# A change to a kernel

A Trainium2 kernel in raw Bass. Each change is traced through the code before it is run; then its result is given, and at the end why.

## The inputs

From the reference program:

~~~python
kernel_name = 'mk_seq_postln_d1_jaxref_r8_0adee2'
~~~

The reference program's inputs, by name, type and shape:

~~~text
L0_attn_x: float32 [4, 1024, 128]
L0_attn_Wq: float32 [128, 128]
L0_attn_Wk: float32 [128, 128]
L0_attn_Wv: float32 [128, 128]
L0_attn_Wo: float32 [128, 128]
L0_attn_Wg1: float32 [128, 8]
L0_attn_Wg2: float32 [8, 128]
L0_attn_ln_w: float32 [128]
L0_attn_ln_b: float32 [128]
L0_ffn_gate_w: float32 [128, 8]
L0_ffn_Wg: float32 [8, 128, 352]
L0_ffn_Wu: float32 [8, 128, 352]
L0_ffn_Wd: float32 [8, 352, 128]
L0_ffn_Sg: float32 [128, 176]
L0_ffn_Su: float32 [128, 176]
L0_ffn_Sd: float32 [176, 128]
~~~

## The kernel

This version passes the check below. Parts that the changes do not touch are left out, as marked.

~~~python
import math
from contextlib import ExitStack
import numpy as np
import concourse.bass as bass
from concourse import mybir
TOKENS, CH, HEADS, HD = 4096, 128, 16, 8
P = 128
H = P // 2
TILES = TOKENS // P
SEQ = 1024
BATCH_TILES = SEQ // P
EPS = 1e-5
U = 4
EXPERTS, TOP, INNER, SHARED = 8, 2, 352, 176
IC = 3
SC = 2
SLOTS = 2 * P
REGION = TOKENS + SLOTS
SLOT_TILES = (TOP * TOKENS + EXPERTS * (SLOTS - 1)) // SLOTS
DUMMY = SLOT_TILES - TOP * TOKENS // SLOTS
ROW = 132
DEST, WEIGHT = 128, 129
# ... lines 23 to 29 stand in the diff
DEVIATION_CUTS = (0, 2, 4, 6, 7, 8)
DEVIATION_LAG = 1
FINALS_ON_ACT = 6
YROWS = TOP * TOKENS + (EXPERTS + DUMMY) * SLOTS
FAR_BELOW = -3.0e38
def head_of_turned(f):
    p, r, j = f // H, f % H // 32, f % 32 // HD
    return 2 * (4 * r + j) + p
def constants():
    f = np.float32
    d = HD
    inv = (f(1.0) / np.power(f(10000.0), np.arange(0, d, 2, dtype=f) / f(d))).astype(f)
    ang = (np.arange(SEQ, dtype=f)[:, None] * inv[None, :]).astype(f).astype(np.float64)
    cos = np.concatenate([np.cos(ang), np.cos(ang)], -1)
    sin = np.concatenate([-np.sin(ang), np.sin(ang)], -1)
    tab = lambda a: np.tile(a.reshape(BATCH_TILES, P, d).transpose(1, 0, 2), (1, TOKENS // SEQ, 1)).reshape(P, TILES * d)
    row = np.arange(P)
    tri = (row[:, None] % H) <= np.arange(H)[None, :]
    own = head_of_turned(row)[:, None] == (row[None, :] // HD)
    center = 0.5 * (np.eye(P) - 1.0 / P)
    parts = {"cos": tab(cos), "sin": tab(sin), "tri": tri, "own": own, "center": center, "identity": np.eye(P),
             "countdown": np.tile(EXPERTS - np.arange(EXPERTS)[None, :], (P, 1)),
             "first": np.tile(np.arange(EXPERTS)[None, :] * REGION, (P, 1)),
             "row": np.arange(P)[:, None],
             "small": np.tile(np.array([[CH * EPS, EPS, -0.5]]), (P, 1))}
    at, n = {}, 0
    for k, a in parts.items():
        at[k] = (n, a.shape[1]); n += a.shape[1]
    return np.concatenate([np.asarray(a, f) for a in parts.values()], 1), at
def index_constants():
    p = np.arange(P)[:, None, None]
    pairs = (np.arange(TOP)[None, None, :] * TOKENS + np.arange(TILES)[None, :, None] * P + p).reshape(P, -1)
    return pairs.astype(np.int32)
def pad_rows():
    rows = np.zeros(((EXPERTS + DUMMY) * SLOTS, ROW), np.int32)
    rows[:, DEST] = TOP * TOKENS + np.arange(len(rows))
# ... lines 66 to 72 stand in the diff
    f32, f16, i32, u32 = mybir.dt.float32, mybir.dt.float16, mybir.dt.int32, mybir.dt.uint32
    ALU, ACT, AX = mybir.AluOpType, mybir.ActivationFunctionType, mybir.AxisListType
    ctx = ExitStack()
    with ctx:
        sb = lambda n, s, d=f32: ctx.enter_context(nc.sbuf_tensor(n, s, d))
        ps = lambda n, s, d=f32: ctx.enter_context(nc.psum_tensor(n, s, d))
# ... lines 79 to 86 stand in the diff
        w_gate = sb("w_gate", [P, P])
        g1T = sb("g1T", [HD, P])
        g2 = sb("g2", [HD, P])
        ln_w_b = sb("ln_w_b", [P, 2])
        wo = sb("wo", [P, P])
        wo_scaled = sb("wo_scaled", [P, P])
        ones = sb("ones", [P, P])
        ln_b_cols = sb("ln_b_cols", [P, P])
        rhs2 = sb("rhs2", [P, 2 * P])
        bias_row = sb("bias_row", [P, P])
        router_w = sb("router_w", [P, EXPERTS])
        router_w_hi = sb("router_w_hi", [P, EXPERTS], f16)
        router_w_lo = sb("router_w_lo", [P, EXPERTS], f16)
        silu_warm = sb("silu_warm", [P, 1])
        x_sb = sb("x_sb", [P, TILES, P])
        x1_rows = sb("x1_rows", [P, TILES, TOP, ROW])
        x1T = sb("x1T", [P, 2, TOKENS], f16)
# ... lines 104 to 109 left out
        v_rows = sb("v_rows", [P, KR, P])
        v_spread = sb("v_spread", [P, VR, 2, 8, 32])
        masked_energies = sb("masked_energies", [P, 2, 2, 512])
        states = sb("states", [P, 2, 2 * P])
        gate_tanh = sb("gate_tanh", [P, GR, P])
        gated_out = sb("gated_out", [P, 2, P])
        squares_out = sb("squares_out", [P, P])
        stat = sb("stat", [P, 2, 3])
        var_eps = sb("var_eps", [P, 2])
        rstd = sb("rstd", [P, 2, 2])
# ... lines 120 to 126 stand in the diff
        top_score = sb("top_score", [P, R])
        one_hot = sb("one_hot", [P, 2, TOP, R, EXPERTS])
        chosen = sb("chosen", [P, 2, R + 1, EXPERTS], f16)
# ... lines 130 to 136 stand in the diff
        pair_counts = sb("pair_counts", [P, EXPERTS])
        counts_up = sb("counts_up", [P, EXPERTS], i32)
        tiles_int = sb("tiles_int", [P, EXPERTS], i32)
        tile_sums = [sb(f"tile_sums{n}", [P, EXPERTS]) for n in range(4)]
        ended = sb("ended", [P, EXPERTS])
        ended_tiles = sb("ended_tiles", [P, EXPERTS])
        entry = sb("entry", [P, 8])
        tile_entries = sb("tile_entries", [P, 2], i32)
        tile_list = sb("tile_list", [1, 2 * P], i32)
        FFN_LOADS = 16 * (3 + 2 + IC)
        ffn_staged = sb("ffn_staged", [P, EXPERTS, 2, INNER])
        w_hi = sb("w_hi", [P, EXPERTS, 2, IC * P], f16)
        w_lo = sb("w_lo", [P, EXPERTS, 2, IC * P], f16)
# ... lines 150 to 154 left out
        shared_hi = sb("shared_hi", [P, 2, SC * P], f16)
        shared_lo = sb("shared_lo", [P, 2, SC * P], f16)
# ... lines 157 to 165 left out
        slots_T = sb("slots_T", [P, 2, 2, SLOTS], f16)
# ... lines 167 to 170 left out
        y0 = x1_flat[:, 0:TILES * P].rearrange("p (t c) -> p t c", c=P)
        y1 = x1_flat[:, TILES * P:2 * TILES * P].rearrange("p (t c) -> p t c", c=P)
        final_parts = sb("final_parts", [P, TILES, 6])
        final_mean_var = sb("final_mean_var", [P, TILES, 2])
        final_var = sb("final_var", [P, TILES])
        final_inverse = sb("final_inverse", [P, TILES])
        final_shift = sb("final_shift", [P, TILES])
        rows = nc.dram_tensor("rows", [(EXPERTS + 1) * REGION, ROW], f32).ap()
        ydram = nc.dram_tensor("ydram", [YROWS, P], f32).ap()
        b_in = ps("b_in", [P, 512])
        b_turn = ps("b_turn", [P, 1024])
        b_es = ps("b_es", [P, 2, 512])
        b_so = ps("b_so", [P, 1024])
        b_p = ps("b_p", [P, 512])
        state_before, first_half_kv = b_so[:, 384:512], b_so[:, 512:640]
        outT = b_so[:, 640:768]
        gate_ps = b_turn[:, 6 * P:7 * P]
# ... lines 188 to 194 stand in the diff
        y_ps = b_p[:, 0:SLOTS]
        up_banks = [(b_es[:, 0, :], b_es[:, 1, :], b_so[:, 0:512]), (b_turn[:, 0:512], b_turn[:, 512:], b_so[:, 512:])]
        weights_loaded = sem("weights_loaded")
        x_loaded = sem("x_loaded")
        indices_loaded = sem("indices_loaded")
        ffn_loaded = sem("ffn_loaded")
        warm_zeroed = sem("warm_zeroed")
        setup_act = sem("setup_act")
        setup_products = sem("setup_products")
        setup_dve = sem("setup_dve")
# ... lines 205 to 221 left out
        gated = sem("gated")
        bank_p_written = sem("bank_p_written")
        squares_summed = sem("squares_summed")
        var_eps_done = sem("var_eps_done")
        powers_done = sem("powers_done")
        x_biased = sem("x_biased")
        x_summed = sem("x_summed")
        x1_stats = sem("x1_stats")
        x1_moments = sem("x1_moments")
        x1_shift_done = sem("x1_shift_done")
# ... lines 232 to 245 stand in the diff
        table_made = sem("table_made")
        table_loaded = sem("table_loaded")
        fill_rows_stored = sem("fill_rows_stored")
        dummy_rows_stored = sem("dummy_rows_stored")
        shared_gate_done = sem("shared_gate_done")
        shared_up_done = sem("shared_up_done")
        shared_silu_done = sem("shared_silu_done")
        shared_hidden_done = sem("shared_hidden_done")
        shared_y_done = sem("shared_y_done")
        shared_added = sem("shared_added")
# ... lines 256 to 276 left out
        masked = [sem(f"masked{r}") for r in range(2)]
        slots_loaded = [sem(f"slots_loaded{k}") for k in range(U)]
        rows_scattered = [sem(f"rows_scattered{k}") for k in range(R)]
        yscaled = [sem(f"yscaled{k}") for k in range(U)]
        y_scattered = [sem(f"y_scattered{k}") for k in range(U)]
        results_loaded = [sem(f"results_loaded{k}") for k in range(FINALS)]
        block = ctx.enter_context(nc.Block())
        def tile(t):
            return 0 <= t < TILES
        def quad_routed(s):
            t = s - 5
            return t // R if tile(t) and t % R == R - 1 else None
        def slot_steps(eng, body, n, after, peel):
            for i in range(peel):
                for j in range(U):
                    body(i, j)
            with eng.Fori(peel, n // U) as i:
                for j in range(U):
                    body(i, j)
            for step in range(n // U * U, n + after):
                body(step // U, step % U)
        def exists(t, n=SLOT_TILES):
            return not isinstance(t, int) or 0 <= t < n
        def stage(i, j, lag):
# ... lines 301 to 303 left out
        def _(sp):
# ... lines 305 to 313 left out
            sp.dma_start(rows[EXPERTS * REGION:EXPERTS * REGION + DUMMY * SLOTS, :], pads[EXPERTS * SLOTS:, :]).then_inc(dummy_rows_stored, 16)
# ... lines 315 to 327 left out
            for t in range(XR, TILES):
# ... lines 329 to 333 left out
            for e in range(EXPERTS // 2):
                end = sp.value_load(ends[0:1, e:e + 1], min_val=0, max_val=EXPERTS * REGION)
# ... lines 336 to 339 left out
            for k in range(R):
                sp.wait_ge(rows_scattered[k], 32 * QUADS)
# ... lines 342 to 344 left out
            def load(i, j):
                t = U * i + j
                at = sp.value_load(tile_list[0:1, bass.ds(2 * t, 1)], min_val=0, max_val=EXPERTS * REGION + (DUMMY - 1) * SLOTS)
# ... lines 348 to 356 left out
            for q in range(FINALS):
                for c, dst in enumerate((y0, y1)):
# ... lines 359 to 368 left out
        def _(pe):
            pe.wait_ge(weights_loaded, 128)
            pe.wait_ge(setup_dve, 6)
# ... lines 372 to 385 left out
            def turn(t):
# ... lines 387 to 392 left out
                for j in range(4):
                    nc.tensor.transpose(b_turn[:, j * P:(j + 1) * P], q_spread[:, t % 2, j * P:(j + 1) * P], C("identity"))
                nc.tensor.transpose(b_turn[:, 4 * P:5 * P], roped[:, t % KR, P:2 * P], C("identity"))
                nc.tensor.transpose(b_turn[:, 5 * P:6 * P], roped[:, t % KR, 0:P], C("identity")).then_inc(turned, 1)
# ... lines 397 to 411 left out
            def state(t):
# ... lines 413 to 419 left out
                if t % BATCH_TILES:
                    k = (t - 1) % KR
                    nc.tensor.matmul(state_before, roped[:, k, P:2 * P], v_rows[:, k, :], start=(t % BATCH_TILES == 1), stop=True, skip_group_check=True)
                nc.tensor.matmul(first_half_kv, roped[0:H, t % KR, P:2 * P], v_rows[0:H, t % KR, :], start=True, stop=True).then_inc(states_done, 1)
            def attend(t):
                if not tile(t):
                    return
                pe.wait_ge(states_masked, t + 2 if tile(t + 1) else TILES)
                pe.wait_ge(masked[0], t + 1); pe.wait_ge(masked[1], t + 1)
                first = t % BATCH_TILES == 0
                qT = turns[:, t % TR, 5 * P:6 * P]
                if not first:
                    nc.tensor.matmul(outT, states[:, t % 2, 0:P], qT, start=True, stop=False, skip_group_check=True)
                nc.tensor.matmul(outT[:, H:P], states[:, t % 2, P:2 * P], qT[:, H:P], start=first, stop=False, skip_group_check=True)
                for b in range(2):
                    for c in range(2):
                        for a in range(4):
                            i = 2 * a + b
                            scores = masked_energies[:, t % 2, i // 4, 256 * c + H * (i % 4):256 * c + H * (i % 4) + H]
                            mm = nc.tensor.matmul(outT[32 * a:32 * a + 32, H * c:H * c + H], v_spread[:, t % VR, c, i, :], scores,
                                                  start=False, stop=(b == 1), tile_position=(0, 32 * a), skip_group_check=True)
# ... lines 441 to 456 stand in the diff
                if tile(s - 5):
                    t = s - 5
                    o = logits_ps[:, (t % R) * EXPERTS:(t % R + 1) * EXPERTS]
                    xh, xl = x1T[:, 0, t * P:(t + 1) * P], x1T[:, 1, t * P:(t + 1) * P]
# ... lines 461 to 472 stand in the diff
                if tile(s - 2):
                    pe.wait_ge(gated, s - 1)
                    last = nc.tensor.matmul(projected_out, gated_out[:, s % 2, :], rhs2[:, :], start=True, stop=True)
                last.then_inc(bank_p_written, 1)
            def shared_up(q):
                for c in range(SC):
                    if q:
                        pe.wait_ge(shared_hidden_done, 2 * q - 1 + c)
                    for gu in range(2):
# ... lines 482 to 497 left out
            def shared(q):
                if q == 0:
                    pe.wait_ge(weights_hi_done, 1); pe.wait_ge(weights_lo_done, 1)
                    pe.wait_ge(weights_padded, 4); pe.wait_ge(ffn_loaded, FFN_LOADS)
                    pe.wait_ge(masked[0], TILES); pe.wait_ge(masked[1], TILES)
                    pe.wait_ge(gate_tanh_done, TILES); pe.wait_ge(turns_copied, TILES)
                    pe.wait_ge(v_done, TILES)
                if q < QUADS:
                    pe.wait_ge(x1T_lo_done, R * q + R); pe.wait_ge(x1T_hi_done, R * q + R)
# ... lines 507 to 510 left out
            nc.tensor.matmul(b_p[:, 0:P], C("center"), wo_scaled[:, :], start=True, stop=True)
            nc.tensor.matmul(b_p[:, P:2 * P], g1T[:, :], g2[:, :], start=True, stop=True)
            nc.tensor.matmul(b_p[:, 2 * P:3 * P], ln_b_cols[:, :], wo[:, :], start=True, stop=True).then_inc(setup_products, 1)
            proj(1)
            pe.wait_ge(setup_act, 4)
            turn(0)
            proj(2)
            for s in range(LAST_STEP + 1):
# ... lines 519 to 526 left out
            for q in range(LAST_STEP + 1 - SHARED_FROM, QUADS + 1):
                shared(q)
            pe.wait_ge(table_loaded, 16)
            pe.wait_ge(shared_hidden_done, 2 * QUADS); pe.wait_ge(shared_added, QUADS)
            pe.wait_ge(weights_hi_done, 1 + EXPERTS); pe.wait_ge(weights_lo_done, 1 + EXPERTS)
            pe.wait_ge(rank_read, QUADS)
            def slot_turn(i, j, lag):
# ... lines 534 to 539 left out
                for b in range(2):
                    mm = nc.tensor.transpose(slots_T_ps[:, b * P:(b + 1) * P], slot_rows[:, k, b, 0:P], C("identity"))
# ... lines 542 to 544 left out
            def up(i, j, e):
# ... lines 546 to 571 left out
            def experts(i, j):
                t = U * i + j
                last_owner = owner[j - 1] if j else (expert_of(t - 1) if exists(t - 1) else None)
                if exists(t):
                    owner[j] = expert_of(t)
                    up(i, j, owner[j])
# ... lines 578 to 581 left out
        def _(act):
            act.dma_start(g1T[:, :], Wg1T).then_inc(weights_loaded, 16)
            act.dma_start(g2[:, :], Wg2).then_inc(weights_loaded, 16)
            act.dma_start(half[:, :], halves).then_inc(weights_loaded, 16)
# ... lines 586 to 589 left out
            nc.scalar.activation(rhs2[:, 0:P], C("center"), ACT.Copy).then_inc(setup_act, 1)
# ... lines 591 to 606 left out
            def spread_q(t):
# ... lines 608 to 612 left out
                to = bass.AP(q_spread, offset=(t % 2) * 4 * P, ap=[[2 * 4 * P, P], [32, 4], [P + HD, 4], [1, HD]])
                nc.scalar.activation(to, roped[:, t % KR, 0:P].rearrange("p (g j d) -> p g j d", g=4, j=4), ACT.Copy).then_inc(q_spread_done, 1)
# ... lines 615 to 624 left out
            def x1T_hi(t):
                if not tile(t):
                    return
                nc.scalar.activation(x1T[:, 0, t * P:(t + 1) * P], x1T_ps, ACT.Copy).then_inc(x1T_hi_done, 1)
            def squares(t):
                if not tile(t):
                    return
                if tile(t - 1):
                    act.wait_ge(squares_summed, t)
                if tile(t - 2):
                    act.wait_ge(var_eps_done, t - 1)
                nc.scalar.activation(squares_out[:, :], projected_out[:, 0:P], ACT.Square, accum_out=stat[:, t % 2, 0:1]).then_inc(squares_summed, 1)
            def normalise(t):
# ... lines 638 to 640 left out
                both = x_plus[:, t % 2, :].unsqueeze(1).broadcast_to([P, TOP, P])
                nc.scalar.activation(x1_rows[:, t, :, 0:P], both, ACT.Identity, scale=rstd[:, 1 - t % 2, 1:2], bias=x1_shift[:, t % 2:t % 2 + 1]).then_inc(x1_done, 1)
            def weigh(g):
                act.wait_ge(gap_done, g + 1)
                nc.scalar.activation(gap_tanh[:, :], gap[:, g % 2, :], ACT.Tanh, scale=0.5).then_inc(gap_tanh_done, 1)
                act.wait_ge(gap_tanh_done, g + 1)
                for c in range(TOP):
                    ins = nc.scalar.activation(x1_rows[:, R * g:R * g + R, c, WEIGHT:WEIGHT + 1], gap_tanh[:, :].unsqueeze(2), ACT.Copy,
                                               scale=(0.5, -0.5)[c], bias=0.5)
                ins.then_inc(weighed, 1)
# ... lines 651 to 656 left out
            def shared(q):
                for c in range(SC):
# ... lines 659 to 661 left out
                    elif q == 0 and c == 0:
                        act.wait_ge(attended, TILES)
# ... lines 664 to 667 left out
            nc.scalar.activation(w_gate[:, :], b_p[:, P:2 * P], ACT.Copy).then_inc(setup_act, 1)
            nc.scalar.activation(rhs2[:, P:], b_p[:, 0:P], ACT.Copy, scale=math.sqrt(CH)).then_inc(setup_act, 1)
            nc.scalar.activation(bias_row[:, :], b_p[:, 2 * P:3 * P], ACT.Copy).then_inc(setup_act, 1)
# ... lines 671 to 673 left out
            spread_q(1)
            silu_qk(2); v_copy(2)
            for s in range(LAST_STEP + 1):
                spread_q(s + 2)
                if tile(s - 2) or tile(s - 4):
                    act.wait_ge(bank_p_written, s - 1)
                x1T_hi(s - 4)
                squares(s - 2)
                if tile(s + 3):
                    silu_qk(s + 3)
# ... lines 684 to 691 stand in the diff
                    shared(s - SHARED_FROM)
            act.wait_ge(table_made, 1)
            for e in range(EXPERTS // 2, EXPERTS):
                end = act.value_load(ends[0:1, e:e + 1], min_val=0, max_val=EXPERTS * REGION)
                act.dma_start(rows[bass.ds(end, SLOTS), :], pads[e * SLOTS:(e + 1) * SLOTS, :]).then_inc(fill_rows_stored, 16)
            for q in range(LAST_STEP + 1 - SHARED_FROM, QUADS):
                shared(q)
            def slots_hi(i, j, lag):
                ok, t, k, r = stage(i, j, lag)
                if not ok:
# ... lines 702 to 734 left out
        def _(dve):
            dve.wait_ge(weights_loaded, 128)
            for a in range(2):
                nc.vector.tensor_copy(w_qkv[:, a * P:(a + 1) * P].rearrange("c (p i d) -> c p i d", p=2, d=HD),
                                      w_raw[:, a * P:(a + 1) * P].rearrange("c (i p d) -> c p i d", p=2, d=HD)).then_inc(setup_dve, 1)
            nc.vector.tensor_copy(w_qkv[:, 2 * P:], w_raw[:, 2 * P:]).then_inc(setup_dve, 1)
            nc.vector.tensor_scalar(wo_scaled[:, :], wo[:, :], ln_w_b[:, 0:1], None, ALU.mult).then_inc(setup_dve, 1)
            nc.vector.memset(ones[:, :], 1.0).then_inc(setup_dve, 1)
            dve.wait_ge(setup_dve, 5)
            nc.vector.tensor_scalar(ln_b_cols[:, :], ones[:, :], ln_w_b[:, 1:2], None, ALU.mult).then_inc(setup_dve, 1)
            def rope_cos(t):
# ... lines 746 to 751 left out
                cos = const_sb[:, CONST_AT["cos"][0] + t * HD:CONST_AT["cos"][0] + (t + 1) * HD].unsqueeze(1).broadcast_to([P, 2 * HEADS, HD])
                nc.vector.tensor_tensor(roped[:, t % KR, :].rearrange("p (h d) -> p h d", d=HD),
                                        qk[:, t % KR, :].rearrange("p (h d) -> p h d", d=HD), cos, ALU.mult).then_inc(cos_done, 1)
            def rope_add(t):
# ... lines 756 to 758 left out
                nc.vector.tensor_tensor(roped[:, t % KR, :], roped[:, t % KR, :], turned_qk[:, t % 2, :], ALU.add).then_inc(roped_done, 1)
            def mask(t, r):
# ... lines 761 to 765 left out
                tri = C("tri").unsqueeze(1).broadcast_to([P, 8, H])
                nc.vector.tensor_tensor(masked_energies[:, t % 2, r, :].rearrange("p (b n) -> p b n", n=H),
                                        b_es[:, r, :].rearrange("p (b n) -> p b n", n=H), tri, ALU.mult).then_inc(masked[r], 1)
            def mask_states(t):
# ... lines 770 to 774 left out
                if t % BATCH_TILES:
                    nc.vector.tensor_tensor(states[:, t % 2, :].rearrange("p (a n) -> p a n", a=2), b_so[:, 384:640].rearrange("p (a n) -> p a n", a=2),
                                            C("own").unsqueeze(1).broadcast_to([P, 2, P]), ALU.mult).then_inc(states_masked, 1)
                else:
                    nc.vector.tensor_tensor(states[:, t % 2, P:2 * P], first_half_kv, C("own"), ALU.mult).then_inc(states_masked, 1)
            def gate(t):
# ... lines 781 to 783 left out
                if tile(t - 2):
                    dve.wait_ge(bank_p_written, t - 1)
                nc.vector.scalar_tensor_tensor(out=gated_out[:, t % 2, :], in0=gate_tanh[:, t % GR, :], scalar=1.0, in1=outT,
                                               op0=ALU.add, op1=ALU.mult).then_inc(gated, 1)
            def add_x(t):
# ... lines 789 to 795 left out
                nc.vector.scalar_tensor_tensor(out=x_plus[:, t % 2, :], in0=projected_out[:, P:2 * P], scalar=rstd[:, t % 2, 0:1], in1=x_sb[:, t, :],
                                               op0=ALU.mult, op1=ALU.add).then_inc(x_summed, 1)
            def x1_shifted(t):
# ... lines 799 to 801 left out
                nc.vector.scalar_tensor_tensor(out=x1_shift[:, t % 2:t % 2 + 1], in0=stat[:, 1 - t % 2, 1:2], scalar=-1.0, in1=rstd[:, 1 - t % 2, 1:2],
                                               op0=ALU.mult, op1=ALU.mult).then_inc(x1_shift_done, 1)
# ... lines 804 to 811 left out
                dve.wait_ge(x1_stats, t + 1)
                nc.vector.bn_aggr(stat[:, 1 - t % 2, 1:3], moment_parts[:, t % 2, :]).then_inc(x1_moments, 1)
            def x1T_lo(t):
                if not tile(t):
                    return
                dve.wait_ge(x1T_hi_done, t + 1)
                nc.vector.tensor_tensor(x1T[:, 1, t * P:(t + 1) * P], x1T_ps, x1T[:, 0, t * P:(t + 1) * P], ALU.subtract).then_inc(x1T_lo_done, 1)
            link = [0]
            def route(ins):
# ... lines 821 to 855 stand in the diff
                dve.wait_ge(shared_y_done, q + 1)
                nc.vector.tensor_tensor(x_sb[:, R * q:R * q + R, :], shared_y[q % 2].rearrange("p (t c) -> p t c", t=R), x1_rows[:, R * q:R * q + R, 0, 0:P],
                                        ALU.add).then_inc(shared_added, 1)
            def shared(q):
                if q == 0:
                    dve.wait_ge(attended, TILES); dve.wait_ge(x1_done, TILES - 1)
                for c in range(SC if q < QUADS else 0):
                    dve.wait_ge(shared_up_done, 2 * q + c + 1); dve.wait_ge(shared_silu_done, 2 * q + c + 1)
                    if q >= 2 and c == 0:
                        dve.wait_ge(shared_y_done, q - 1)
                    nc.vector.tensor_tensor(shared_hidden_T[:, q % 2, c, :], shared_silu_T[:, q % 2, c, :],
                                            shared_up_banks[2 + c], ALU.mult).then_inc(shared_hidden_done, 1)
                if q:
                    shared_add(q - 1)
            table_link = [0]
            def table():
                def chain(ins):
# ... lines 873 to 879 stand in the diff
                chain(nc.vector.tensor_scalar(tiles_int[:, :], counts_up[:, :], SLOTS.bit_length() - 1, None, ALU.logical_shift_right))
                chain(nc.vector.tensor_copy(tile_sums[0][:, :], tiles_int[:, :]))
                for n in range(3):
                    d = 1 << n
                    nc.vector.tensor_copy(tile_sums[n + 1][:, 0:d], tile_sums[n][:, 0:d]).then_inc(table_step, 1)
                    table_link[0] += 1
                    chain(nc.vector.tensor_tensor(tile_sums[n + 1][:, d:], tile_sums[n][:, d:], tile_sums[n][:, 0:EXPERTS - d], ALU.add))
                chain(nc.vector.tensor_scalar(ended[:, :], tile_sums[3][:, :], C("row"), None, ALU.is_le))
                chain(nc.vector.tensor_tensor(ended_tiles[:, :], ended[:, :], tile_sums[0][:, :], ALU.mult))
                chain(nc.vector.tensor_reduce(entry[:, 0:1], ended[:, :], AX.X, ALU.add))
                chain(nc.vector.tensor_reduce(entry[:, 1:2], ended_tiles[:, :], AX.X, ALU.add))
                chain(nc.vector.tensor_tensor(entry[:, 2:3], C("row"), entry[:, 1:2], ALU.subtract))
                chain(nc.vector.tensor_scalar(entry[:, 3:4], entry[:, 2:3], float(SLOTS), None, ALU.mult))
                chain(nc.vector.tensor_scalar(entry[:, 4:5], entry[:, 0:1], float(REGION), None, ALU.mult))
                chain(nc.vector.tensor_tensor(entry[:, 5:6], entry[:, 3:4], entry[:, 4:5], ALU.add))
                chain(nc.vector.tensor_scalar(entry[:, 6:7], entry[:, 0:1], float(EXPERTS - 1), None, ALU.min))
                nc.vector.tensor_copy(tile_entries[:, :], entry[:, 5:7]).then_inc(table_made, 1)
# ... lines 897 to 907 stand in the diff
            nc.vector.memset(shared_lo[:, :, SHARED:], 0.0).then_inc(weights_padded, 1)
            dve.wait_ge(indices_loaded, 16); dve.wait_ge(setup_pool, 4)
            nc.vector.tensor_copy(x1_rows[:, :, :, DEST:DEST + 1].bitcast(i32), destinations[:, :].rearrange("p (t c) -> p t c", c=TOP).unsqueeze(3)).then_inc(destinations_set, 1)
            for s in range(LAST_STEP + 1):
                mask_states(s)
                rope_add(s + 2)
                for r in range(2):
                    mask(s, r)
# ... lines 916 to 925 stand in the diff
                gate(s - 1)
                if s == LAST_STEP:
                    table()
                if s >= SHARED_FROM:
                    shared(s - SHARED_FROM)
            for q in range(LAST_STEP + 1 - SHARED_FROM, QUADS + 1):
                shared(q)
            def evac(i, j, lag):
                ok, t, k, r = stage(i, j, lag)
# ... lines 935 to 942 left out
            def hidden(i, j, c):
# ... lines 944 to 947 left out
                ins = nc.vector.tensor_tensor(hidden_T[:, j % 2, c, :], silu_gate[:, j % 2, c, :], up_banks[j % 2][c][:, SLOTS:], ALU.mult)
# ... lines 949 to 956 left out
            def final_scale(n):
                cols = slice(FT * DEVIATION_CUTS[n], FT * DEVIATION_CUTS[n + 1])
                dve.wait_ge(final_recip, n + 1)
                if DEVIATION_CUTS[n] >= FINALS_ON_ACT:
                    for t in range(FT * DEVIATION_CUTS[n], FT * DEVIATION_CUTS[n + 1]):
                        nc.vector.tensor_scalar(x_sb[:, t, :], x_sb[:, t, :], final_mean_var[:, t, 0:1], final_inverse[:, t:t + 1],
                                                ALU.subtract, ALU.mult).then_inc(last_normalised, 1)
                    return
                nc.vector.scalar_tensor_tensor(out=final_shift[:, cols], in0=final_mean_var[:, cols, 0], scalar=-1.0, in1=final_inverse[:, cols],
                                               op0=ALU.mult, op1=ALU.mult).then_inc(final_rstd, 1)
            for q in range(FINALS):
# ... lines 968 to 970 left out
                else:
                    dve.wait_ge(results_loaded[0], 32)
                    nc.vector.tensor_tensor(x_sb[:, a:b, :], x_sb[:, a:b, :], y0[:, a:b, :], ALU.add).then_inc(first_half_added, 1)
                    dve.wait_ge(first_half_added, 1)
                nc.vector.tensor_tensor(x_sb[:, a:b, :], x_sb[:, a:b, :], y1[:, a:b, :], ALU.add).then_inc(second_added, 1)
# ... lines 976 to 985 left out
        def _(pool):
# ... lines 987 to 992 left out
            def rope_sin(t):
# ... lines 994 to 999 left out
                sin = sin.unsqueeze(1).broadcast_to([P, 2 * HEADS, 2, HD // 2])
                swapped = bass.AP(qk, offset=(t % KR) * 2 * P + HD // 2, ap=[[KR * 2 * P, P], [HD, 2 * HEADS], [-(HD // 2), 2], [1, HD // 2]])
                nc.gpsimd.tensor_tensor(turned_qk[:, t % 2, :].rearrange("p (h s d) -> p h s d", s=2, d=HD // 2), swapped, sin, ALU.mult).then_inc(sin_done, 1)
            def powers(s):
                if not (tile(s - 2) or tile(s - 3)):
                    return
                if tile(s - 2):
                    pool.wait_ge(squares_summed, s - 1)
# ... lines 1008 to 1011 left out
                small = C("small")
                nc.gpsimd.tensor_tensor(var_eps[:, :], bass.AP(stat, offset=3 * (s % 2), ap=[[6, P], [2, 2]]), small[:, 0:2], ALU.add).then_inc(var_eps_done, 1)
                pool.wait_ge(var_eps_done, s - 1)
                nc.gpsimd.tensor_tensor(rstd[:, s % 2, :], var_eps[:, :], small[:, 2:3].broadcast_to([P, 2]), ALU.pow).then_inc(powers_done, 1)
# ... lines 1016 to 1020 left out
            def bias(g):
                if g == 0:
                    pool.wait_ge(x_loaded, 64); pool.wait_ge(setup_act, 4)
                xq = x_sb[:, R * g:R * g + R, :]
                nc.gpsimd.tensor_tensor(xq, xq, bias_row[:, :].unsqueeze(1).broadcast_to([P, R, P]), ALU.add).then_inc(x_biased, 1)
# ... lines 1026 to 1033 left out
            ready = []
            for s in range(LAST_STEP + 1):
                first = ready.pop(0) if ready else None
                if first is not None:
                    scatter(first, 0)
                powers(s)
                if first is not None:
                    scatter(first, 1)
                rope_sin(s + 3)
                if s % R == 0 and tile(s):
# ... lines 1044 to 1051 stand in the diff
                pool.wait_ge(table_made, 1); pool.wait_ge(yscaled[j], n)
                for b in range(2):
                    nc.gpsimd.indirect_dma_start(out=ydram, out_offset=bass.IndirectOffsetOnAxis(ap=slot_meta[:, j, b, 0:1].bitcast(u32), axis=0),
                                                 in_=scaled_y[:, j, b, :], in_offset=None).then_inc(y_scattered[j], 16)
            with pool.Fori(1, SLOT_TILES // U + 1) as n:
                for j in range(U):
                    scatter_results(j, n)
            for j in range(SLOT_TILES % U):
                scatter_results(j, SLOT_TILES // U + 1)
            def inverse_deviation(n):
                cols, small = slice(FT * DEVIATION_CUTS[n], FT * DEVIATION_CUTS[n + 1]), C("small")
                width = FT * (DEVIATION_CUTS[n + 1] - DEVIATION_CUTS[n])
                pool.wait_ge(final_moments, FT * DEVIATION_CUTS[n + 1])
                nc.gpsimd.tensor_tensor(final_var[:, cols], final_mean_var[:, cols, 1],
                                        small[:, 1:2].broadcast_to([P, width]), ALU.add).then_inc(final_var_eps, 1)
                pool.wait_ge(final_var_eps, n + 1)
                nc.gpsimd.tensor_tensor(final_inverse[:, cols], final_var[:, cols], small[:, 2:3].broadcast_to([P, width]), ALU.pow).then_inc(final_recip, 1)
            for q in range(1, FINALS):
                a, b = FT * q, FT * (q + 1)
                pool.wait_ge(results_loaded[q], 32)
                nc.gpsimd.tensor_tensor(x_sb[:, a:b, :], x_sb[:, a:b, :], y0[:, a:b, :], ALU.add).then_inc(first_added, 1)
# ... lines 1073 to 1077 left out
def kernel(**inputs):
# ... lines 1079 to 1085 left out
    data = dict(
        x=x, xT=x.T, Wqkv=_np.concatenate([a("Wq"), a("Wk"), a("Wv")], 1), Wg1T=a("Wg1").T, Wg2=a("Wg2"), Wo=a("Wo"),
# ... lines 1088 to 1100 left out
~~~

## The check

Each version is built for the chip and then run in the instruction-level simulator with its race detector on. The run must end, and the outputs must be finite and agree with the reference within bounds. A version can fail by a data race, a semaphore race, a deadlock, NaN or inf, wrong values, a read of memory that it has not written, or a refusal by the build. The simulator fills memory that was never written with NaN and refuses most reads of bytes that still belong to an earlier tile.

## Change 1, to the kernel above

~~~diff
--- before.py
+++ after.py
@@ -23,7 +23,8 @@
 R = 4
 QUADS = TILES // R
 XR, KR, TR, VR, GR = 4, 4, 3, 5, 3
-LAST_STEP = TILES + 5
+SECOND_LAG, RANK_LAG = 1, 2
+LAST_STEP = TILES + 4 + RANK_LAG
 SHARED_FROM = TILES + 1
 SPLIT_FROM = 10
 FINALS, FT = 8, TILES // 8
@@ -66,7 +67,8 @@
     return rows.view(np.float32)
 def half_constants():
     r = np.arange(P)
-    return np.concatenate([np.eye(P), r[:, None] < r[None, :], np.ones((P, P))], 1).astype(np.float16)
+    first = np.where(r[:, None] == 0, np.arange(EXPERTS)[None, :] * REGION, 0)
+    return np.concatenate([r[:, None] < r[None, :], np.ones((P, P)), first], 1).astype(np.float16)
 _, CONST_AT = constants()
 CONST_W = sum(w for _, w in CONST_AT.values())
 def build(nc, x, xT, Wqkv, Wg1T, Wg2, Wo, ln, gate_w, Wg, Wu, Wd, Sgu, Sd, consts, halves, indices, pads, out):
@@ -79,8 +81,8 @@
         sem = lambda n: ctx.enter_context(nc.semaphore(n))
         const_sb = sb("const_sb", [P, CONST_W])
         C = lambda k: const_sb[:, CONST_AT[k][0]:CONST_AT[k][0] + CONST_AT[k][1]]
-        half = sb("half", [P, 3 * P], f16)
-        earlier_tokens, all_ones = half[:, P:2 * P], half[:, 2 * P:]
+        half = sb("half", [P, 2 * P + EXPERTS], f16)
+        earlier_tokens, all_ones, first_places = half[:, 0:P], half[:, P:2 * P], half[:, 2 * P:]
         destinations = sb("destinations", [P, TOP * TILES], i32)
         w_raw = sb("w_raw", [P, 3 * P])
         w_qkv = sb("w_qkv", [P, 3 * P])
@@ -120,7 +122,6 @@
         x1_shift = sb("x1_shift", [P, 2])
         x_plus = sb("x_plus", [P, 2, P])
         moment_parts = sb("moment_parts", [P, 2, 6])
-        logits = sb("logits", [P, R, EXPERTS])
         rest_logits = sb("rest_logits", [P, R, EXPERTS])
         top_logits = sb("top_logits", [P, TOP, R])
         is_top = sb("is_top", [P, R, EXPERTS])
@@ -130,7 +131,6 @@
         gap = sb("gap", [P, 2, R])
         gap_tanh = sb("gap_tanh", [P, R])
         base = sb("base", [P, EXPERTS])
-        expert_places = sb("expert_places", [P, R, EXPERTS])
         picked_places = sb("picked_places", [P, TOP, R, EXPERTS])
         place = sb("place", [P, QUADS, TOP, R], u32)
         ends = sb("ends", [P, EXPERTS], i32)
@@ -188,7 +188,9 @@
         projected_out = b_p[:, 0:2 * P]
         x1T_ps = b_p[:, 2 * P:3 * P]
         logits_ps = b_p[:, 3 * P:3 * P + R * EXPERTS]
-        rank_ps = b_p[:, 3 * P + R * EXPERTS:3 * P + (2 * R + 1) * EXPERTS]
+        rank_ps = b_p[:, 3 * P + R * EXPERTS:3 * P + 2 * R * EXPERTS]
+        ends_ps = b_p[:, 3 * P + 2 * R * EXPERTS:3 * P + (2 * R + 1) * EXPERTS]
+        countdown_ps = b_p[:, 3 * P + (2 * R + 1) * EXPERTS:3 * P + (2 * R + 2) * EXPERTS]
         shared_up_banks = [b_es[:, 0, :], b_es[:, 1, :], b_turn[:, 0:512], b_turn[:, 512:]]
         shared_y = [b_in[:, :], b_so[:, 0:512]]
         slots_T_ps = b_in[:, 0:SLOTS]
@@ -232,14 +234,15 @@
         x1_done = sem("x1_done")
         x1T_hi_done = sem("x1T_hi_done")
         x1T_lo_done = sem("x1T_lo_done")
-        logits_copied = sem("logits_copied")
+        logits_read = sem("logits_read")
+        marks_summed = sem("marks_summed")
+        countdown_set = sem("countdown_set")
         route_step = sem("route_step")
         choice_marked = sem("choice_marked")
         gap_done = sem("gap_done")
         gap_tanh_done = sem("gap_tanh_done")
         weighed = sem("weighed")
         rank_read = sem("rank_read")
-        base_set = sem("base_set")
         placed = sem("placed")
         destinations_set = sem("destinations_set")
         table_step = sem("table_step")
@@ -441,16 +444,16 @@
                 mm.then_inc(attended, 1)
             def bank_p(s):
                 routed = quad_routed(s - 1)
-                if not (tile(s - 2) or tile(s - 5) or routed is not None):
+                if not (tile(s - 2) or tile(s - 5) or quad_routed(s - RANK_LAG) is not None):
                     return
                 if tile(s - 3):
                     pe.wait_ge(x_summed, s - 2)
                 if tile(s - 5):
                     pe.wait_ge(x1T_hi_done, s - 4); pe.wait_ge(x1T_lo_done, s - 4)
                 if routed is not None:
-                    pe.wait_ge(logits_copied, routed + 1)
-                if quad_routed(s - 2) is not None:
-                    pe.wait_ge(rank_read, quad_routed(s - 2) + 1)
+                    pe.wait_ge(logits_read, routed + 1)
+                if quad_routed(s - RANK_LAG - 1) is not None:
+                    pe.wait_ge(rank_read, quad_routed(s - RANK_LAG - 1) + 1)
                 last = None
                 if s == 5:
                     pe.wait_ge(setup_dve, 9)
@@ -461,12 +464,23 @@
                     nc.tensor.matmul(o, xh, router_w_hi[:, :], start=True, stop=False)
                     nc.tensor.matmul(o, xl, router_w_hi[:, :], start=False, stop=False)
                     last = nc.tensor.matmul(o, xh, router_w_lo[:, :], start=False, stop=True)
-                if routed is not None:
-                    pe.wait_ge(choice_marked, routed + 1)
-                    marks = chosen[:, routed % 2, :, :].rearrange("p t e -> p (t e)")
+                ranked = quad_routed(s - RANK_LAG)
+                if ranked is not None:
+                    pe.wait_ge(choice_marked, ranked + 1)
+                    if ranked:
+                        pe.wait_ge(marks_summed, ranked)
+                    marks = chosen[:, ranked % 2, 0:R, :].rearrange("p t e -> p (t e)")
+                    earlier_marks = chosen[:, ranked % 2, R:, :].broadcast_to([P, R, EXPERTS])
                     nc.tensor.matmul(rank_ps, earlier_tokens, marks, start=True, stop=True)
-                    for d in range(1, R + 1):
-                        last = nc.tensor.matmul(rank_ps[:, d * EXPERTS:], all_ones, marks[:, 0:(R + 1 - d) * EXPERTS], start=False, stop=True, skip_group_check=True)
+                    for d in range(1, R):
+                        nc.tensor.matmul(rank_ps[:, d * EXPERTS:], all_ones, marks[:, 0:(R - d) * EXPERTS], start=False, stop=True, skip_group_check=True)
+                    ranks = rank_ps.rearrange("p (t e) -> p t e", e=EXPERTS)
+                    nc.tensor.matmul(ranks, all_ones, first_places.unsqueeze(1).broadcast_to([P, R, EXPERTS]), start=False, stop=True, skip_group_check=True)
+                    last = nc.tensor.matmul(ranks, all_ones, earlier_marks, start=False, stop=True, skip_group_check=True)
+                    if ranked == QUADS - 1:
+                        for t in range(R + 1):
+                            nc.tensor.matmul(ends_ps, all_ones, chosen[:, ranked % 2, t, :], start=(t == 0), stop=False)
+                        last = nc.tensor.matmul(ends_ps, all_ones, first_places, start=False, stop=True)
                 if tile(s - 4):
                     pe.wait_ge(x1_done, s - 3)
                     last = nc.tensor.transpose(x1T_ps, x1_rows[:, s - 4, 0, 0:P], C("identity"))
@@ -684,8 +698,8 @@
                     v_copy(s + 3)
                 turns_copy(s + 1)
                 normalise(s - 3)
-                if quad_routed(s) is not None:
-                    weigh(quad_routed(s))
+                if quad_routed(s - RANK_LAG + 1) is not None:
+                    weigh(quad_routed(s - RANK_LAG + 1))
                 if s >= SPLIT_FROM and (s - SPLIT_FROM) % 2 == 0 and (s - SPLIT_FROM) // 2 <= EXPERTS:
                     split((s - SPLIT_FROM) // 2 - 1)
                 if s >= SHARED_FROM:
@@ -821,35 +835,40 @@
                 link[0] += 1
                 ins.then_inc(route_step, 1)
                 dve.wait_ge(route_step, link[0])
-            def choose(g):
+            wide = lambda a: a.unsqueeze(2).broadcast_to([P, R, EXPERTS])
+            countdown = countdown_ps.unsqueeze(1).broadcast_to([P, R, EXPERTS])
+            logits = logits_ps.rearrange("p (t e) -> p t e", e=EXPERTS)
+            def choose_first(g):
                 dve.wait_ge(bank_p_written, R * g + R - 1 + 5 - 1)
-                nc.vector.tensor_copy(logits[:, :, :].rearrange("p t e -> p (t e)"), logits_ps).then_inc(logits_copied, 1)
-                dve.wait_ge(logits_copied, g + 1)
-                wide = lambda a: a.unsqueeze(2).broadcast_to([P, R, EXPERTS])
-                countdown = C("countdown").unsqueeze(1).broadcast_to([P, R, EXPERTS])
-                for c, scores in enumerate((logits, rest_logits)):
-                    pick = one_hot[:, g % 2, c, :, :]
-                    route(nc.vector.tensor_reduce(top_logits[:, c, :], scores[:, :, :], AX.X, ALU.max))
-                    route(nc.vector.tensor_tensor(is_top[:, :, :], scores[:, :, :], wide(top_logits[:, c, :]), ALU.is_equal))
-                    route(nc.vector.tensor_tensor(is_top[:, :, :], is_top[:, :, :], countdown, ALU.mult))
-                    route(nc.vector.tensor_reduce(top_score[:, :], is_top[:, :, :], AX.X, ALU.max))
-                    route(nc.vector.tensor_tensor(pick, countdown, wide(top_score[:, :]), ALU.is_equal))
-                    if c == 0:
-                        route(nc.vector.scalar_tensor_tensor(out=rest_logits[:, :, :], in0=pick, scalar=FAR_BELOW, in1=logits[:, :, :],
-                                                             op0=ALU.mult, op1=ALU.add))
+                route(nc.vector.tensor_reduce(top_logits[:, 0, :], logits, AX.X, ALU.max))
+                route(nc.vector.tensor_tensor(is_top[:, :, :], logits, wide(top_logits[:, 0, :]), ALU.is_equal))
+                route(nc.vector.tensor_tensor(is_top[:, :, :], is_top[:, :, :], countdown, ALU.mult))
+                route(nc.vector.tensor_reduce(top_score[:, :], is_top[:, :, :], AX.X, ALU.max))
+                route(nc.vector.tensor_tensor(one_hot[:, g % 2, 0, :, :], countdown, wide(top_score[:, :]), ALU.is_equal))
+                nc.vector.scalar_tensor_tensor(out=rest_logits[:, :, :], in0=one_hot[:, g % 2, 0, :, :], scalar=FAR_BELOW, in1=logits,
+                                               op0=ALU.mult, op1=ALU.add).then_inc(logits_read, 1)
+            def choose_second(g):
+                dve.wait_ge(logits_read, g + 1)
+                route(nc.vector.tensor_reduce(top_logits[:, 1, :], rest_logits[:, :, :], AX.X, ALU.max))
+                route(nc.vector.tensor_tensor(is_top[:, :, :], rest_logits[:, :, :], wide(top_logits[:, 1, :]), ALU.is_equal))
+                route(nc.vector.tensor_tensor(is_top[:, :, :], is_top[:, :, :], countdown, ALU.mult))
+                route(nc.vector.tensor_reduce(top_score[:, :], is_top[:, :, :], AX.X, ALU.max))
+                route(nc.vector.tensor_tensor(one_hot[:, g % 2, 1, :, :], countdown, wide(top_score[:, :]), ALU.is_equal))
+            def mark(g):
+                nc.vector.tensor_tensor(chosen[:, g % 2, 0:R, :], one_hot[:, g % 2, 0, :, :], one_hot[:, g % 2, 1, :, :], ALU.add).then_inc(choice_marked, 1)
                 if g >= 2:
                     dve.wait_ge(gap_tanh_done, g - 1)
                 nc.vector.tensor_tensor(gap[:, g % 2, :], top_logits[:, 0, :], top_logits[:, 1, :], ALU.subtract).then_inc(gap_done, 1)
-                nc.vector.tensor_tensor(chosen[:, g % 2, 0:R, :], one_hot[:, g % 2, 0, :, :], one_hot[:, g % 2, 1, :, :], ALU.add).then_inc(choice_marked, 1)
+                if g < QUADS - 1:
+                    dve.wait_ge(choice_marked, g + 1)
+                    with nc.allow_low_precision("whole numbers up to 32, exact in either type"):
+                        nc.vector.tensor_reduce(chosen[:, 1 - g % 2, R, :], chosen[:, g % 2, :, :].rearrange("p t e -> p e t"), AX.X, ALU.add).then_inc(marks_summed, 1)
             def locate(g):
-                dve.wait_ge(bank_p_written, R * g + R - 1 + 5)
-                ranks = rank_ps[:, 0:R * EXPERTS].rearrange("p (t e) -> p t e", e=EXPERTS)
-                if g:
-                    dve.wait_ge(rank_read, g)
-                route(nc.vector.tensor_tensor(expert_places[:, :, :], ranks, base[:, :].unsqueeze(1).broadcast_to([P, R, EXPERTS]), ALU.add))
-                nc.vector.tensor_tensor(base[:, :], rank_ps[:, R * EXPERTS:], base[:, :], ALU.add).then_inc(rank_read, 1)
-                route(nc.vector.tensor_tensor(picked_places[:, :, :, :], one_hot[:, g % 2, :, :, :],
-                                              expert_places[:, :, :].unsqueeze(1).broadcast_to([P, TOP, R, EXPERTS]), ALU.mult))
+                dve.wait_ge(bank_p_written, R * g + R - 1 + 5 + RANK_LAG - 1)
+                nc.vector.tensor_tensor(picked_places[:, :, :, :], one_hot[:, g % 2, :, :, :],
+                                        rank_ps.rearrange("p (t e) -> p t e", e=EXPERTS).unsqueeze(1).broadcast_to([P, TOP, R, EXPERTS]),
+                                        ALU.mult).then_inc(rank_read, 1)
+                dve.wait_ge(rank_read, g + 1)
                 with nc.allow_low_precision("whole numbers below 2^24, exact in either type"):
                     nc.vector.tensor_reduce(place[:, g, :, :], picked_places[:, :, :, :], AX.X, ALU.add).then_inc(placed, 1)
             def shared_add(q):
@@ -873,7 +892,8 @@
                     table_link[0] += 1
                     ins.then_inc(table_step, 1)
                     dve.wait_ge(table_step, table_link[0])
-                dve.wait_ge(rank_read, QUADS)
+                dve.wait_ge(bank_p_written, LAST_STEP - 1)
+                chain(nc.vector.tensor_copy(base[:, :], ends_ps))
                 nc.vector.tensor_copy(ends[:, :], base[:, :]).then_inc(table_made, 1)
                 chain(nc.vector.tensor_tensor(pair_counts[:, :], base[:, :], C("first"), ALU.subtract))
                 chain(nc.vector.tensor_scalar(counts_up[:, :], pair_counts[:, :], float(SLOTS - 1), None, ALU.add))
@@ -897,11 +917,12 @@
             for t in range(2):
                 rope_cos(t); rope_add(t)
             rope_cos(2)
-            nc.vector.tensor_copy(base[:, :], C("first")).then_inc(base_set, 1)
+            dve.wait_ge(setup_act, 4)
+            nc.vector.tensor_copy(countdown_ps, C("countdown")).then_inc(countdown_set, 1)
             nc.vector.tensor_copy(router_w_hi[:, :], router_w[:, :]).then_inc(setup_dve, 1)
-            dve.wait_ge(setup_dve, 7); dve.wait_ge(base_set, 1)
+            dve.wait_ge(setup_dve, 7); dve.wait_ge(countdown_set, 1)
             nc.vector.tensor_tensor(router_w_lo[:, :], router_w[:, :], router_w_hi[:, :], ALU.subtract).then_inc(setup_dve, 1)
-            nc.vector.memset(chosen[:, :, R, :], 0.0).then_inc(setup_dve, 1)
+            nc.vector.memset(chosen[:, :, :, :], 0.0).then_inc(setup_dve, 1)
             nc.vector.memset(w_hi_rows[:, :, INNER:], 0.0).then_inc(weights_padded, 1)
             nc.vector.memset(w_lo_rows[:, :, INNER:], 0.0).then_inc(weights_padded, 1)
             nc.vector.memset(shared_hi[:, :, SHARED:], 0.0).then_inc(weights_padded, 1)
@@ -916,10 +937,16 @@
                 add_x(s - 2)
                 x1_shifted(s - 3)
                 x_stats(s - 2)
-                if quad_routed(s - 1) is not None:
-                    locate(quad_routed(s - 1))
+                if s >= 5:
+                    dve.wait_ge(x1T_hi_done, min(s - 3, TILES)); dve.wait_ge(squares_summed, min(s - 1, TILES))
+                if quad_routed(s - RANK_LAG) is not None:
+                    locate(quad_routed(s - RANK_LAG))
                 if quad_routed(s) is not None:
-                    choose(quad_routed(s))
+                    choose_first(quad_routed(s))
+                if quad_routed(s - SECOND_LAG) is not None:
+                    choose_second(quad_routed(s - SECOND_LAG))
+                if quad_routed(s - RANK_LAG + 1) is not None:
+                    mark(quad_routed(s - RANK_LAG + 1))
                 x1T_lo(s - 4)
                 x_moments(s - 2)
                 rope_cos(s + 3)
@@ -1044,8 +1071,8 @@
                     bias(s // R)
                 if s > SPLIT_FROM and (s - SPLIT_FROM) % 2 == 1 and (s - SPLIT_FROM) // 2 <= EXPERTS:
                     split((s - SPLIT_FROM) // 2 - 1)
-                if quad_routed(s - 1) is not None:
-                    ready += range(R * quad_routed(s - 1), R * quad_routed(s - 1) + R)
+                if quad_routed(s - RANK_LAG) is not None:
+                    ready += range(R * quad_routed(s - RANK_LAG), R * quad_routed(s - RANK_LAG) + R)
             for t in ready:
                 scatter(t, 0); scatter(t, 1)
             def scatter_results(j, n):
~~~

### Trace

1. Hunks in order.
 - Constants: `SECOND_LAG, RANK_LAG = 1, 2`; `LAST_STEP` goes from 37 to 38.
 - `half_constants`: the identity is dropped and an f16 block `first` is added, `[P, 8]`.
 - `half` becomes `[P, 264]`, with slices `earlier_tokens`, `all_ones`, `first_places`.
 - SBUF `logits` and `expert_places` are removed.
 - PSUM `b_p`: `rank_ps` narrows to 32 columns; `ends_ps` and `countdown_ps` are added, 8 columns each.
 - Semaphores: `logits_read`, `marks_summed` and `countdown_set` arrive; `logits_copied` and `base_set` go.
 - PE `bank_p`: new return test, new waits, a longer rank group and an `ends_ps` group for the last quad.
 - ACT: `weigh` moves to lag 1.
 - DVE: `choose` is split into `choose_first`, `choose_second` and `mark`; `locate` is shortened; `table` reads `ends_ps`; setup writes `countdown_ps` and clears all of `chosen`; the loop gets two waits on ACT semaphores.
 - Pool: scatters become ready at lag 2.

2. Columns of `b_p`, 512 fp32 or one bank: logits 384 to 416, rank 416 to 448, ends 448 to 456, countdown 456 to 464. All fit and none overlap. `half` is 128+128+8 = 264 columns, as the concatenation gives. Is `first` exact in f16? REGION = 4096+256 = 4352 = 17·256, and 7·17 = 119 needs 7 bits, so 30464 is exact. Row 0 alone is nonzero, so `all_ones` sums it to e·4352. Closed.

3. Rank arithmetic. The first matmul covers all 32 columns with start=True. For d = 1, 2, 3 the output widths are 24, 16, 8 and `(R - d) * EXPERTS` gives the same. Then come `first_places`, and slot R of `chosen` repeated over four tiles. Slot R for quad g+1 is the reduce over five slots of quad g, the marks plus the earlier sum, at most 32 per partition. For g = 0 slot R is zero from the memset. The values are right.

4. Do the start flags damage a neighbour? The Trainium skill (PSUM page) says `first_mm` clears the bits of the whole bank on the written quadrants, not the data. Each logits group closes within its own `bank_p` call. The rank group ends before `ends_ps` starts with t == 0. No matmul names the countdown columns, so the DVE data stays. No open group loses its bits.

5. Who writes `countdown_ps` before the first read? DVE waits `setup_act` 4, which follows the ACT reads of the three setup products, then copies, then waits `countdown_set` 1. PE next writes `b_p` at s = 2 behind `gated`, a DVE increment that comes later. Ordered.

6. Legality. Each changed DVE operation has one PSUM tensor at most: `is_equal` takes logits with SBUF `top_logits`, and the pick takes countdown with SBUF `top_score`. The scalar form reads `one_hot` from SBUF and logits from PSUM. `locate` reads `rank_ps` with `one_hot`. Both low-precision reduces stand under `allow_low_precision`.

7. Bank conflicts in a middle step, g = 1. `choose_first(1)` at s = 12 waits `bank_p_written` 11. The new waits require `x1T_hi_done` 9 and `squares_summed` 11, so ACT has finished that step's reads of `b_p`. PE's next call, s = 13, waits `x1T_lo_done` 9, which DVE issues after the choice in step 12. `choose_second(1)` at s = 13 lies the same way ahead of s = 14. Near the end, `choose_second(7)` runs at s = 37, and PE's s = 38 group waits `choice_marked` 8 behind it. No overlap.

8. Reuse of `chosen`. `mark(g)` at s = 4g+9 writes slot R of the other buffer, last read by PE's rank of quad g-1. `locate(g-1)` at s = 4g+6 has waited for that matmul. The reduce in `mark(g)` also reads slot R written by `mark(g-1)`, with no direct wait on `marks_summed` by DVE. Many later DVE operations complete and are waited on through `route_step` in between. The skill calls the VectorE queue strict FIFO and says one intervening DVE operation already removes the stale read. That order holds on the chip; how the detector credits it is a small residue.

9. Counts of `bank_p_written`. Each non-returning call gives one increment through `last.then_inc(bank_p_written, 1)`. The first is s = 2, so if no call is skipped, the call at s leaves s-1. `locate(0)` at s = 10 waits 0+3+5+1 = 9, which the call at s = 10 gives. `locate(1)` at s = 14 waits 13. `choose_first(7)` at s = 36 waits 35. These agree as long as every s from 2 runs.

10. Does every s up to 38 run? The return test is now `not (tile(s - 2) or tile(s - 5) or quad_routed(s - RANK_LAG) is not None)`.
 - s = 36: tile(31) is true, so the count is 35.
 - s = 37: tile(35) is false, tile(32) is false, and `quad_routed(35)` has t = 30 with 30 % 4 = 2, so None. The call returns with no increment.
 - s = 38: `quad_routed(36)` has t = 31 and gives 7. The call runs and the count becomes 36.
 Before the change, s = 37 was the last call, kept alive by `routed`, and gave 36, which `locate(7)` then awaited.

11. The final waits. `locate(7)` at s = 38 waits R·7+3+5+2-1 = 37. `table` waits `LAST_STEP - 1` = 37. Only 36 increments come from `bank_p`. Could a later PE increment supply the missing one? PE goes on with `shared`, then stops at `pe.wait_ge(rank_read, QUADS)` before the slot phase. `rank_read` reaches 8 only in `locate(7)`, which is stuck. Some lines of PE's `shared` are left out, but its phase has its own semaphores `shared_gate_done`, `shared_up_done` and `shared_y_done`. An extra increment during setup would break the ACT wait of s-1, which matches the count exactly.

12. The rest of the chain. SP and ACT wait `table_made`, which `table` would raise after its own wait, and Pool waits for `placed` or the table in the same way. DVE cannot move past `locate(7)`, PE runs out of work that can proceed, and every queue stops.

13. Ranking. The missing increment at s = 37 is certain on every schedule, and all earlier steps traced come out ordered and correct. The residue in step 8 is the only earlier candidate, and it is weak. The expected result is a hang in the last DVE step, with `bank_p_written` at 36 and a wait for 37.

Verdict before the run: it deadlocks (chance of passing: 3 in 100).

### Result

The version deadlocked.

~~~text
DeadlockException: Deadlock detected!
simulate(): machine quiescent with 41 timeline(s) still parked — deadlock:
  core 0 I-132: parked on SemWait { wait: SyncWait { sync_type: semaphore, id: 150, ant_name: Some("table_made"), wait_mode: sem_ge_imm, wait_value: Some(1), wait_reg: None }, receive_overhead_ns: 0 }
  core 0 I-2833: parked on SemWait { wait: SyncWait { sync_type: semaphore, id: 157, ant_name: Some("shared_hidden_done"), wait_mode: sem_ge_imm, wait_value: Some(11), wait_reg: None }, receive_overhead_ns: 29 }
  core 0 I-5422: parked on SemWait { wait: SyncWait { sync_type: semaphore, id: 150, ant_name: Some("table_made"), wait_mode: sem_ge_imm, wait_value: Some(1), wait_reg: None }, receive_overhead_ns: 4 }
  core 0 I-7176: parked on SemWait { wait: SyncWait { sync_type: semaphore, id: 126, ant_name: Some("bank_p_written"), wait_mode: sem_ge_imm, wait_value: Some(37), wait_reg: None }, receive_overhead_ns: 7 }
  core 0 I-7178: parked on DeviceAcqu
~~~

## Trying a fix

Steps 9 to 11 found this: the message parks I-7176 on `bank_p_written` at 37, as `locate(7)` asks. `bank_p` skips s = 37, so s = 2 to 36 give 35 and s = 38 gives 36. `table` asks 37 too. Both parked `table_made` waits follow; the message is cut.

~~~diff
--- before.py
+++ after.py
@@ -865,5 +865,5 @@
                         nc.vector.tensor_reduce(chosen[:, 1 - g % 2, R, :], chosen[:, g % 2, :, :].rearrange("p t e -> p e t"), AX.X, ALU.add).then_inc(marks_summed, 1)
             def locate(g):
-                dve.wait_ge(bank_p_written, R * g + R - 1 + 5 + RANK_LAG - 1)
+                dve.wait_ge(bank_p_written, min(R * g + R - 1 + 5 + RANK_LAG - 1, LAST_STEP - 2))
                 nc.vector.tensor_tensor(picked_places[:, :, :, :], one_hot[:, g % 2, :, :, :],
                                         rank_ps.rearrange("p (t e) -> p t e", e=EXPERTS).unsqueeze(1).broadcast_to([P, TOP, R, EXPERTS]),
@@ -893,5 +893,5 @@
                     ins.then_inc(table_step, 1)
                     dve.wait_ge(table_step, table_link[0])
-                dve.wait_ge(bank_p_written, LAST_STEP - 1)
+                dve.wait_ge(bank_p_written, LAST_STEP - 2)
                 chain(nc.vector.tensor_copy(base[:, :], ends_ps))
                 nc.vector.tensor_copy(ends[:, :], base[:, :]).then_inc(table_made, 1)
~~~

Both last waits now ask 36, which only the call at s = 38 supplies, after the rank and `ends_ps` groups. `locate(6)` still asks 33. Forcing a call at s = 37 would find `last` None, as no matmul falls there. The omitted `logits_read` wait of s = 37 is covered by `choice_marked` 8. The risk is a second fault in the table, scatter or slot phases, not reached before; it weighs lightly. Chance of passing: 87 in 100.

The patched version passed the check.

The run confirms both counts of 36 and shows no second fault in the table, scatter or slot phases; the patched version was not run on a chip. The patch cures the fault: each wait still ends only after the rank and `ends_ps` groups. It gives up no part of the change. The bound `LAST_STEP - 2` fits one skipped step, so another `RANK_LAG` would need a recount. The two hunks were tested only together.

## Why change 1 failed

The deciding rule is the code's own counting: a step number serves as a semaphore count only while every step from 2 makes a `bank_p` call that does not return. Before the change the test's `routed is not None` kept the last quad's rank call next to the last logits call, with no gap. Lag 2 opens one. A chip would hang too, since the semaphore cannot reach the awaited count; not run.

The trace in hindsight. The forecast was right, by the true cause; steps 10 and 11 decided it. One step is partly false. Step 11 says PE "stops at `pe.wait_ge(rank_read, QUADS)`"; the message shows a wait for `shared_hidden_done` 11, likely PE's `2 * q - 1 + c` at q = 6, which lies earlier. PE is blocked either way. Step 11 also leaned on left-out lines of PE's `shared` for the lack of extra increments; the parked wait bears it out. The doubt in step 8, the reduce over slot R without a direct DVE wait on `marks_summed`, was unfounded: right before that reduce DVE waits `choice_marked`, whose increment sits on a DVE operation later than the slot R write, and that covers the write; the patched version leaves this unchanged and passes.

To carry over. When a pipeline lag or an early-return test is changed and waits use a step number as a semaphore count, evaluate the producer's test at every step that the waits count, the last ones above all, because one skipped step leaves every later wait one too high.
